# A change to a kernel

A Trainium2 kernel in raw Bass. Each change is traced through the code before it is run; then its result is given, and at the end why.

## The inputs

The reference program's inputs, by name, type and shape:

~~~text
x: float32 [2, 512, 128]
ctx_1024: float32 [2, 32, 128]
mask_BxS2_bk1: bool [2, 32]
mask_BxS2_bk0: bool [2, 32]
L0_xattn_Wq: float32 [128, 128]
L0_xattn_Wk: float32 [128, 128]
L0_xattn_Wv: float32 [128, 128]
L0_xattn_Wo: float32 [128, 128]
L0_ffn_gate_w: float32 [128, 8]
L0_ffn_sh_gate: float32 [128, 256]
L0_ffn_sh_up: float32 [128, 256]
L0_ffn_sh_down: float32 [256, 128]
L0_ffn_rt_gate: float32 [8, 128, 256]
L0_ffn_rt_up: float32 [8, 128, 256]
L0_ffn_rt_down: float32 [8, 256, 128]
L1_xattn_rms_scale: float32 [128]
L1_xattn_q_w: float32 [4, 128, 32]
L1_xattn_kv_w: float32 [2, 1, 128, 32]
L1_xattn_out_w: float32 [4, 32, 128]
L1_ffn_gate_w: float32 [128, 8]
L1_ffn_w1: float32 [8, 128, 512]
L1_ffn_b1: float32 [8, 512]
L1_ffn_w2: float32 [8, 512, 128]
L1_ffn_b2: float32 [8, 128]
~~~

## The kernel

This version passes the check below. Parts that the changes do not touch are left out, as marked.

~~~python
from contextlib import ExitStack
import numpy as np
import concourse.bass as bass
from concourse import mybir
ALU = mybir.AluOpType
ACT = mybir.ActivationFunctionType
F32 = mybir.dt.float32
F32R = mybir.dt.float32r
BF16 = mybir.dt.bfloat16
U8 = mybir.dt.uint8
U32 = mybir.dt.uint32
AX_X = mybir.AxisListType.X
P = 128
B, S, D = 2, 512, 128
T = S // P
SC = 32
H0, H1 = 16, 4
HD0, HD1 = D // H0, D // H1
E = 8
# ... lines 20 to 23 left out
U0 = E + 1
# ... lines 25 to 32 left out
ATT0 = dict(stats=0, normed=1, turned=2, scores01=2, sub01=3, scores23=3, sub23=4, sums=5, probs01=6, probs23=7,
            out=8, add=9, normed2=10, turned2=11, logits=11, route=12, _n=13)
ATT1 = dict(y=0, add_y=1, normed=2, turned=3, queries=3, rotate=4, scores=4, softmax=5, sums=6, probs=6, out=7,
            add=8, normed2=9, turned2=10, logits=10, route=11, weights=12, bias=13, _n=15)
BESIDE = {(0, 0): (0, 1), (0, 1): (2, 1), (1, 0): (2, 2)}
PA_ = dict(ctxT=0, wkT=64, wvT=192, wq=320, woT=448, bm0=576, bm0s=592, ident=608, _end=736)
PB_ = dict(qw=0, kw=128, vw=160, ow=192, rms=320, gate0=321, gate1=329, b1=337, bm1=369, bm1s=373,
           cosk=377, sink=409, iota=441, _end=449)
def two_moe_layers(nc, x, pack_a, pack_b, selectors, b2_rows, rope_q, ctx, masks, w0, w1, out):
    with ExitStack() as stack:
        def sb(name, shape, dt=F32):
            return stack.enter_context(nc.sbuf_tensor(name, shape, dt))
        def sem(name):
            return stack.enter_context(nc.semaphore(name))
        bank = [stack.enter_context(nc.psum_tensor(f"bank{i}", [P, 512], F32)) for i in range(8)]
        def tiles(ap):
            return ap.rearrange("p (t d) -> p t d", t=T)
        X = sb("X", [P, B, T, D])
# ... lines 51 to 57 left out
        ones1 = sb("ones1", [1, P], BF16)
# ... lines 59 to 62 left out
        VW0 = sb("VW0", [P, B, 4, D])
        zT = sb("zT", [P, S])
        Sc = sb("Sc", [P, T, H0, SC])
        PT = KVbd[:].rearrange("p k b h s -> p (k b h s)").rearrange("p (t c q) -> p t c q", t=T, c=4)
        mx0 = sb("mx0", [P, T, H0])
        sm0 = sb("sm0", [P, T, H0])
        rs0 = sb("rs0", [P, T, H0])
# ... lines 70 to 73 left out
        mn = sb("mn", [B * SC, D])
        mnT = sb("mnT", [P, B * SC])
# ... lines 76 to 84 left out
        VW1 = sb("VW1", [P, B, D])
        qr = sb("qr", [P, 2, S])
# ... lines 87 to 91 left out
        st = sb("st", [P, T, 6])
        mv = sb("mv", [P, T, 2])
        ve = sb("ve", [P, T])
# ... lines 95 to 101 stand in the diff
        top = sb("top", [P, T, 8])
        ix = sb("ix", [P, T, 8], U32)
# ... lines 104 to 112 left out
        cT16 = sb("cT16", [2 * E, B, S], F32R)
        selr = sb("selr", [2 * E, E, P], F32R)
        b2hi = sb("b2hi", [2 * E, D], F32R)
        b2lo = sb("b2lo", [2 * E, D], F32R)
        b2c = sb("b2c", [P, S])
# ... lines 118 to 128 left out
        hlo = sb("hlo", [P, HR, S], F32R)
        yT = sb("yT", [P, S])
# ... lines 131 to 133 left out
        acc = sb("acc", [P, S])
        ident = pa[:, PA_["ident"]:PA_["ident"] + P]
        def a_(name, n):
            return pa[:, PA_[name]:PA_[name] + n]
        def b_(name, n):
            return pb[:, PB_[name]:PB_[name] + n]
        def over_rows(ap, n):
            return ap.unsqueeze(1).to_broadcast([ap.shape[0], n, ap.shape[1]])
        def over_cols(ap, n):
            return ap.unsqueeze(2).to_broadcast([ap.shape[0], ap.shape[1], n])
        names = """pa_in pb_in sel_in b2_in rope_in ctx_in mask_in out_stored
            const_set maskb_set kv0_psum kbd0_set m0_psum m0_set vbd0_set vw0_psum vw0_set
            csq_set cve_set crs_set mn_set mnT_psum mnT_set rms1_set wts1_set kv1_psum kr_parts kr_set kvbd1_set
# ... lines 147 to 153 stand in the diff
            down0_done up_psum gelu_hi_set gelu_set hi1_set lo1_set down1_done cb_psum cbs_set ym_set acc_set
            accT_psum""".split()
        s = {n: sem(n) for n in names}
        x_in = [sem(f"x_in{g}") for g in range(B)]
        w_in = [sem(f"w_in{i}") for i in range(RAW)]
# ... lines 159 to 167 stand in the diff
            return 2 * C0 * ((n // E) * U0 + n % E + 2)
        def w1_free(e):
            units = min(U0, -(-(e + 1) * W1C // W0C))
# ... lines 171 to 176 stand in the diff
            if slot >= first and (slot - first) % every == 0:
                next(side, None)
        x_d = x.rearrange("b (p t) d -> b p (t d)", t=T)
        out_d = out.rearrange("b (p t) d -> b p (t d)", t=T)
# ... lines 181 to 189 stand in the diff
                    sp.dma_start(raw[:, w % RAW, 0:W0C], w0[w]).then_inc(w_in[w % RAW], 16)
                else:
                    sp.dma_start(raw[:, w % RAW, :], w1[w - U0]).then_inc(w_in[w % RAW], 16)
            for g in range(B):
                sp.wait_ge(s["x_updated"], x_count("o", g))
                sp.dma_start(out_d[g], X[:, g].rearrange("p t d -> p (t d)")).then_inc(s["out_stored"], 16)
            sp.wait_ge(s["out_stored"], 16 * B)
        @block.gpsimd
        def _(pool):
            nc.gpsimd.memset(neg_half[:], -0.5)
            nc.gpsimd.memset(ones1[:], 1.0).then_inc(s["const_set"], 1)
            pool.wait_ge(s["const_set"], 1)
            def power(stage, g):
                pool.wait_ge(s["ve_set"], ln_count(stage, g))
# ... lines 204 to 207 left out
            def weights_low(w):
                r = w % RAW
                if w < U0:
                    hi, lo, c = w0hi[:, w], w0lo[:, w], W0C
                    pool.wait_ge(s["w0hi_set"], w + 1)
                else:
                    hi, lo, c = w1hi[:, w - U0], w1lo[:, w - U0], W1C
                    pool.wait_ge(s["w1hi_set"], w - U0 + 1)
                pool.wait_ge(w_in[r], 16 * (w // RAW + 1))
                nc.gpsimd.tensor_tensor(lo, raw[:, r, 0:c], hi.bitcast(F32), ALU.subtract).then_inc(s["w_lo_set"], 1)
            def normalise0(g, t):
                pool.wait_ge(s["rs0_set"], g * T + t + 1)
                nc.gpsimd.tensor_tensor(Sc[:, t], Sc[:, t],
                                        over_cols(rs0[:, t], SC), ALU.mult).then_inc(s["p_norm"], 1)
            def attention0(g):
                for k in range(ATT0["_n"]):
                    if k == ATT0["stats"]:
                        power("a", g)
                    if k == ATT0["sums"]:
                        for t in range(T):
                            normalise0(g, t)
# ... lines 229 to 234 stand in the diff
            def attention1(g):
                for k in range(ATT1["_n"]):
                    if k == ATT1["add_y"]:
                        power("b", g)
                    if k == ATT1["rotate"]:
                        pool.wait_ge(s["q_sin"], g + 1)
                        nc.gpsimd.tensor_tensor(qr[:, 0], qr[:, 0], qr[:, 1], ALU.add).then_inc(s["q_set"], 1)
# ... lines 242 to 244 left out
                    if k == ATT1["add"]:
                        power("B", g)
                    yield
            def mask_x(n):
# ... lines 249 to 251 left out
                pool.wait_ge(s["ohs_set"], g + 1)
                if n >= 2:
                    pool.wait_ge(s["xmT_psum"], n - 1)
                nc.gpsimd.tensor_tensor(xm[:, n % 2], ZF[:, g], over_cols(ohs[:, g, :, e], D),
                                        ALU.mult).then_inc(s["xm_set"], 1)
            def add_y(n):
# ... lines 258 to 264 left out
                    pool.wait_ge(s["acc_set"], n)
                nc.gpsimd.tensor_tensor(acc[:], ym[:, n % 2], b2c[:] if e == 0 else acc[:],
# ... lines 267 to 275 stand in the diff
                    for c in range(C0):
                        tick(side, 0, g, u * C0 + c)
# ... lines 278 to 280 left out
                        if c == 1 and g == 0 and u + 3 < U0:
                            weights_low(u + 3)
                        if g == 1 and u * C0 + c in W1_AT0:
                            weights_low(U0 + W1_AT0[u * C0 + c])
            for g in range(B):
                side = attention1(1) if g == 0 else None
                for e in range(E):
                    for c in range(C1):
# ... lines 289 to 291 left out
                        if g == 0 and e * C1 + c in W1_AT1:
                            weights_low(U0 + W1_AT1[e * C1 + c])
            add_y(B * E - 1)
        @block.scalar
        def _(act):
            act.dma_start(pa[:], pack_a).then_inc(s["pa_in"], 16)
# ... lines 298 to 303 left out
            def copy(out_, in_):
                return nc.scalar.activation(out_, in_, ACT.Copy)
            def attention0(g):
                for k in range(ATT0["_n"]):
                    if k == ATT0["turned"]:
# ... lines 309 to 311 left out
                        copy(zT[:], bank[6][:]).then_inc(s["zaT_set"], 1)
                    if k == ATT0["sub23"]:
# ... lines 314 to 332 stand in the diff
                    if k == ATT0["route"]:
                        act.wait_ge(s["top_set"], T * r_count(0, g))
                        nc.scalar.activation(th[:], top[:, :, 0], ACT.Tanh, scale=0.5).then_inc(s["th_set"], 1)
                    if k == 1 and g == 1:
                        act.wait_ge(s["vw1_psum"], 1)
                        copy(VW1[:], bank[6][:, 0:B * D].rearrange("p (b d) -> p b d", b=B)).then_inc(s["vw1_set"], 1)
                    yield
            def attention1(g):
                for k in range(ATT1["_n"]):
                    if k == ATT1["y"]:
# ... lines 343 to 345 left out
                        copy(yT[:], bank[4][:]).then_inc(s["yT_set"], 1)
                    if k == ATT1["turned"]:
# ... lines 348 to 352 left out
                        copy(zT[:], bank[7][:]).then_inc(s["zaT_set"], 1)
# ... lines 354 to 362 left out
                    if k == ATT1["turned2"]:
                        act.wait_ge(s["zfT_psum"], r_count(1, g))
                        act.wait_ge(s["gu_psum"], 2 * (g * N0 + C0))
                        copy(zhi[:, g], bank[7][:]).then_inc(s["zhi_set"], 1)
                    if k == ATT1["route"]:
                        act.wait_ge(s["df_set"], g + 1)
                        nc.scalar.activation(th[:], df[:], ACT.Tanh, scale=0.5).then_inc(s["th_set"], 1)
                    if k == ATT1["weights"] + 1:
                        act.wait_ge(s["cT_psum"], g + 1)
                        copy(cT16[:, g], bank[7][0:2 * E, :]).then_inc(s["cT_set"], 1)
                    if k == ATT1["bias"] + 1:
# ... lines 374 to 376 left out
                        copy(b2c[:], bank[6][:]).then_inc(s["b2c_set"], 1)
                    yield
            def masked_high(n):
# ... lines 380 to 382 left out
                copy(xmhi[:, n % 2], bank[5][:]).then_inc(s["xmhi_set"], 1)
            def hidden_high(i):
# ... lines 385 to 387 left out
                copy(hhi[:, i % HR], h[:, i % HB]).then_inc(s["hhi_set"], 1)
            def weights1_high(e):
                w = U0 + e
                act.wait_ge(w_in[w % RAW], 16 * (w // RAW + 1))
                act.wait_ge(s["down0_done"], w1_free(e))
                copy(w1hi[:, e], raw[:, w % RAW, :]).then_inc(s["w1hi_set"], 1)
# ... lines 394 to 404 stand in the diff
                copy(b2hi[:], b2[:]).then_inc(s["b2hi_set"], 1)
            folded_keys(0)
            for _ in attention0(0):
                pass
            for g in range(B):
                side = attention1(0) if g else attention0(1)
                for u in range(U0):
                    for c in range(C0):
                        i = g * N0 + u * C0 + c
                        tick(side, 0, g, u * C0 + c)
                        act.wait_ge(s["gu_psum"], 2 * i + 1)
# ... lines 416 to 422 stand in the diff
                        if g == 1 and u * C0 + c in W1_AT0:
                            weights1_high(W1_AT0[u * C0 + c])
            hidden_high(B * N0 - 1)
            nc.scalar.preload_act_table(ACT.Gelu)
            for g in range(B):
                side = attention1(1) if g == 0 else None
                for e in range(E):
                    for c in range(C1):
# ... lines 431 to 446 left out
                        if c == 2:
# ... lines 448 to 451 left out
                            copy(cbs[:, n % 2], bank[5][:]).then_inc(s["cbs_set"], 1)
                        if g == 0 and e * C1 + c in W1_AT1:
                            weights1_high(W1_AT1[e * C1 + c])
# ... lines 455 to 463 stand in the diff
                    v.bn_aggr(mv[:, t], st[:, t]).then_inc(s["aggr_set"], 1)
                dve.wait_ge(s["aggr_set"], n * T)
                if stage == "b":
                    v.tensor_scalar(ve[:], mv[:, :, 1], 1.0 + RMS_EPS, RMS_EPS * LN_EPS, ALU.mult,
                                    ALU.add).then_inc(s["ve_set"], 1)
                else:
                    v.tensor_scalar(ve[:], mv[:, :, 1], LN_EPS, None, ALU.add).then_inc(s["ve_set"], 1)
            def normalise(stage, g, out_):
                dve.wait_ge(s["rstd_set"], ln_count(stage, g))
                for t in range(T):
                    last = v.tensor_scalar(out_[:, t], X[:, g, t], mv[:, t, 0:1], rstd[:, t:t + 1],
                                           ALU.subtract, ALU.mult)
                last.then_inc(s["za_set" if stage in "ab" else "zf_set"], 1)
            def setup0():
                dve.wait_ge(s["mask_in"], 16)
                for k, fill in enumerate((MASKED0, MASKED1)):
                    last = v.tensor_scalar(maskb[:, k], mask_u8[:, k], -1.0, fill, ALU.add, ALU.mult)
                last.then_inc(s["maskb_set"], 1)
                dve.wait_ge(s["kv0_psum"], 1)
                blocks_of_keys(0)
            def blocks_of_keys(b):
                v.tensor_tensor(Kbd[:, b], over_rows(bank[7][:, b * SC:(b + 1) * SC], H0),
                                over_cols(a_("bm0s", H0), SC), ALU.mult).then_inc(s["kbd0_set"], 1)
            def setup0_rest():
                blocks_of_keys(1)
                for b in range(B):
                    last = v.tensor_tensor(Vbd[:, b], over_rows(bank[7][:, (B + b) * SC:(B + b + 1) * SC], H0),
                                           over_cols(a_("bm0", H0), SC), ALU.mult)
                last.then_inc(s["vbd0_set"], 1)
            def setup1_weights():
                dve.wait_ge(s["ctx_in"], 16)
                v.tensor_tensor(csq[:], ctx_sb[:], ctx_sb[:], ALU.mult).then_inc(s["csq_set"], 1)
                dve.wait_ge(s["csq_set"], 1)
                v.reduce_sum(cms[:], csq[:], AX_X).then_inc(s["csq_set"], 1)
# ... lines 498 to 503 stand in the diff
                half = HD1 // 2
                v.tensor_scalar(wq1[:], q4, rms1[:], None, ALU.mult)
                v.tensor_scalar(wq1s[:, :, 0:half], q4[:, :, half:HD1], rms1[:], None, ALU.mult)
                v.tensor_scalar(wq1s[:, :, half:HD1], q4[:, :, 0:half], rms1[:], None, ALU.mult)
                kw = b_("kw", HD1)
                v.tensor_scalar(wk1[:], over_rows(kw, H1), rms1[:], None, ALU.mult)
                v.tensor_scalar(wk1s[:, :, 0:half], over_rows(kw[:, half:HD1], H1), rms1[:], None, ALU.mult)
                v.tensor_scalar(wk1s[:, :, half:HD1], over_rows(kw[:, 0:half], H1), rms1[:], None, ALU.mult)
                v.tensor_scalar(wv1[:], over_rows(b_("vw", HD1), H1), rms1[:], None,
# ... lines 513 to 519 stand in the diff
                v.tensor_tensor(kr[:, 2], kr[:, 0], kr[:, 1], ALU.add).then_inc(s["kr_set"], 1)
                for b in range(B):
                    v.tensor_tensor(Vbd1[:, b], over_rows(kv[:, 2, b], H1), over_cols(b_("bm1", H1), SC), ALU.mult)
                dve.wait_ge(s["kr_set"], 1)
                for b in range(B):
                    last = v.tensor_tensor(Kbd1[:, b], over_rows(kr[:, 2, b], H1), over_cols(b_("bm1s", H1), SC),
# ... lines 526 to 542 stand in the diff
                dve.wait_ge(s["lg_psum"], n)
                v.tensor_copy(lg[:], bank[6][:, 0:T * E].rearrange("p (t e) -> p t e", t=T)).then_inc(s["lg_set"], 1)
                dve.wait_ge(s["lg_set"], n)
                for t in range(T):
                    v.max(top[:, t], lg[:, t]).then_inc(s["top_set"], 1)
                for t in range(T):
                    dve.wait_ge(s["top_set"], (n - 1) * T + t + 1)
                    last = v.max_index(ix[:, t], top[:, t], lg[:, t])
                last.then_inc(s["ix_set"], 1)
                if layer:
                    v.tensor_tensor(df[:], top[:, :, 0], top[:, :, 1], ALU.subtract).then_inc(s["df_set"], 1)
                dve.wait_ge(s["ix_set"], n)
                v.tensor_copy(ixf[:], ix[:, :, 0:2]).then_inc(s["ixf_set"], 1)
                dve.wait_ge(s["ixf_set"], n)
                v.tensor_tensor(oh[:], over_rows(b_("iota", E), T), over_cols(ixf[:, :, 0], E),
                                ALU.is_equal).then_inc(s["oh_set"], 1)
# ... lines 559 to 570 stand in the diff
                        dve.wait_ge(x_in[g], 16)
                        statistics("a", g)
                        if g == 0:
                            setup0()
                    if k == ATT0["normed"]:
                        if g:
                            dve.wait_ge(s["zaT_psum"], g)
# ... lines 578 to 611 stand in the diff
                        route(0, g)
                        dve.wait_ge(s["th_set"], r_count(0, g))
                        v.tensor_scalar(sc[:, :, 0], th[:], 0.5, 0.5, ALU.mult, ALU.add).then_inc(s["sc_set"], 1)
# ... lines 615 to 622 stand in the diff
                    if k == ATT1["add_y"]:
                        dve.wait_ge(s["yT_psum"], g + 1)
                        add_x(g, bank[6][:])
                        dve.wait_ge(s["x_updated"], x_count("f", g))
                        statistics("b", g)
# ... lines 628 to 638 left out
                    if k == ATT1["softmax"]:
                        dve.wait_ge(s["l1_psum"], g + 1)
                        logits = bank[6][:].rearrange("p (n s) -> p n s", s=SC)
                        v.reduce_max(mx1[:], logits, AX_X).then_inc(s["mx1_set"], 1)
# ... lines 643 to 645 left out
                        v.tensor_tensor(S1[:], logits, over_cols(mx1[:], SC), ALU.subtract).then_inc(s["s1_sub"], 1)
                    if k == ATT1["sums"]:
                        dve.wait_ge(s["s1_exp"], g + 1)
                        v.reduce_sum(sm1[:], S1[:], AX_X).then_inc(s["sm1_set"], 1)
                        dve.wait_ge(s["sm1_set"], g + 1)
                        v.reciprocal(rs1[:], sm1[:]).then_inc(s["rs1_set"], 1)
# ... lines 652 to 686 left out
            def masked_low(n):
# ... lines 688 to 690 left out
                v.tensor_tensor(xmlo[:, n % 2], bank[5][:], xmhi[:, n % 2].bitcast(F32),
                                ALU.subtract).then_inc(s["xmlo_set"], 1)
            def hidden_low(i):
# ... lines 694 to 696 left out
                v.tensor_tensor(hlo[:, i % HR], h[:, i % HB], hhi[:, i % HR].bitcast(F32),
                                ALU.subtract).then_inc(s["hlo_set"], 1)
            for _ in attention0(0):
                pass
            dve.wait_ge(s["b2hi_set"], 1)
            v.tensor_tensor(b2lo[:], b2[:], b2hi[:].bitcast(F32),
                            ALU.subtract).then_inc(s["b2lo_set"], 1)
            for g in range(B):
                side = attention1(0) if g else attention0(1)
                for u in range(U0):
                    for c in range(C0):
                        i = g * N0 + u * C0 + c
                        tick(side, 0, g, u * C0 + c)
                        if c == 0 and g == 0 and u + 3 < U0:
# ... lines 711 to 713 left out
                        if i >= HB:
                            dve.wait_ge(s["hhi_set"], i - HB + 1)
# ... lines 716 to 722 stand in the diff
            hidden_low(B * N0 - 1)
            def weigh_y(n):
# ... lines 725 to 729 left out
            for g in range(B):
                side = attention1(1) if g == 0 else None
                for e in range(E):
                    for c in range(C1):
# ... lines 734 to 745 left out
                        v.tensor_tensor(hlo[:, j % HR], h[:, j % HB], hhi[:, j % HR].bitcast(F32),
                                        ALU.subtract).then_inc(s["lo1_set"], 1)
# ... lines 748 to 754 left out
        def _(pe):
            mm, tr = nc.tensor.matmul, nc.tensor.transpose
            def product(out_, hi, lo, xhi, xlo, start, stop):
                mm(out_, hi, xhi, start=start, stop=False)
                mm(out_, hi, xlo, start=False, stop=False)
                return mm(out_, lo, xhi, start=False, stop=stop)
            def transpose_tiles(dst, src):
                for t in range(T):
# ... lines 763 to 792 stand in the diff
                    if k == 0 and g == 1:
                        pe.wait_ge(s["kvbd1_set"], 1)
                        pe.wait_ge(s["lg_set"], 1)
                        for b in range(B):
                            last = mm(bank[6][:, b * D:(b + 1) * D], Vbd1[:, b].rearrange("p h s -> p (h s)"),
                                      b_("ow", D), start=True, stop=True)
                        last.then_inc(s["vw1_psum"], 1)
                    if k == ATT0["normed"]:
# ... lines 801 to 803 left out
                        transpose_tiles(bank[6], ZA).then_inc(s["zaT_psum"], 1)
                    if k == ATT0["scores01"]:
# ... lines 806 to 812 stand in the diff
                        scores0(g, 1)
                    if k == ATT0["scores23"]:
# ... lines 815 to 819 left out
                    if k == ATT0["probs01"]:
                        transpose_probs0(g, 0)
# ... lines 822 to 836 stand in the diff
                        pe.wait_ge(s["zf_set"], r_count(0, g))
                        transpose_tiles(bank[7], ZF[:, g]).then_inc(s["zfT_psum"], 1)
                    if k == ATT0["logits"]:
                        logits(0, g)
                    yield
            def setup0_keys():
                pe.wait_ge(s["pa_in"], 16)
                mm(bank[7][:, 0:B * SC], a_("wkT", D), a_("ctxT", B * SC), start=True, stop=True)
                mm(bank[7][:, B * SC:2 * B * SC], a_("wvT", D), a_("ctxT", B * SC), start=True,
                   stop=True).then_inc(s["kv0_psum"], 1)
                fold_keys(0)
            def fold_keys(b):
                pe.wait_ge(s["kbd0_set"], b + 1)
                mm(bank[b][:], a_("wq", D), Kbd[:, b].rearrange("p h s -> p (h s)"), start=True,
                   stop=True).then_inc(s["m0_psum"], 1)
            def fold_values():
                pe.wait_ge(s["vbd0_set"], 1)
                for b in range(B):
                    for c in range(4):
                        last = mm(bank[2 + b][:, c * D:(c + 1) * D],
                                  Vbd[:, b, 4 * c:4 * c + 4].rearrange("p h s -> p (h s)"), a_("woT", D),
                                  start=True, stop=True)
# ... lines 859 to 869 stand in the diff
                for k in range(ATT1["_n"]):
                    if k == ATT1["y"]:
# ... lines 872 to 874 left out
                        else:
                            pe.wait_ge(s["lg_set"], B)
                        for t in range(T):
                            last = tr(bank[6][:, t * P:(t + 1) * P], yT[:, t * P:(t + 1) * P], ident)
                        last.then_inc(s["yT_psum"], 1)
# ... lines 880 to 882 left out
                    if k == ATT1["queries"]:
                        pe.wait_ge(s["zaT_set"], B + g + 1)
                        pe.wait_ge(s["x_updated"], x_count("f", g))
                        mm(bank[6][:], wq1[:].rearrange("p h d -> p (h d)"), zT[:], start=True,
# ... lines 887 to 889 left out
                    if k == ATT1["scores"]:
                        pe.wait_ge(s["q_set"], g + 1)
                        for t in range(T):
# ... lines 893 to 895 left out
                            last = mm(o, ones1[:], over_rows(maskb[:, 1, g * SC:(g + 1) * SC], H1), start=False,
                                      stop=True)
                        last.then_inc(s["l1_psum"], 1)
                    if k == ATT1["probs"]:
                        pe.wait_ge(s["p1_norm"], g + 1)
                        for t in range(T):
                            last = tr(bank[7][:, t * P:(t + 1) * P],
                                      S1[:, t * H1:(t + 1) * H1].rearrange("p h s -> p (h s)"), ident)
                        last.then_inc(s["p1T_psum"], 1)
                    if k == ATT1["out"]:
                        pe.wait_ge(s["p1T_set"], g + 1)
                        for t in range(T):
                            last = mm(bank[6][:, t * D:(t + 1) * D], P1T[:, t], VW1[:, g], start=True, stop=True)
                        last.then_inc(s["o1_psum"], 1)
                    if k == ATT1["normed2"]:
                        pe.wait_ge(s["zf_set"], r_count(1, g))
                        transpose_tiles(bank[7], ZF[:, g]).then_inc(s["zfT_psum"], 1)
                    if k == ATT1["logits"]:
                        logits(1, g)
                    if k == ATT1["weights"]:
                        pe.wait_ge(s["c16_set"], g + 1)
                        pe.wait_ge(s["zlo_set"], r_count(1, g))
                        for t in range(T):
                            last = tr(bank[7][0:2 * E, t * P:(t + 1) * P], c16[:, t].bitcast(F32), ident)
                        last.then_inc(s["cT_psum"], 1)
                    if k == ATT1["bias"]:
                        pe.wait_ge(s["cT_set"], g + 1)
                        pe.wait_ge(s["b2lo_set"], 1)
                        mm(bank[6][:], b2hi[:], cT16[:, g], start=True, stop=False)
                        mm(bank[6][:], b2lo[:], cT16[:, g], start=False, stop=True).then_inc(s["b2_psum"], 1)
                    yield
            def transpose_sum(g):
# ... lines 928 to 930 left out
                else:
                    pe.wait_ge(s["x_updated"], x_count("o", 0))
                for t in range(T):
                    last = tr(bank[6][:, t * P:(t + 1) * P], acc[:, t * P:(t + 1) * P], ident)
                last.then_inc(s["accT_psum"], 1)
            def transpose_masked(n):
# ... lines 937 to 942 stand in the diff
                u, c = divmod(r, C0)
                pe.wait_ge(s["hlo_set"], i + 1)
                if r == 0 and g:
                    pe.wait_ge(s["yT_set"], g)
                o = 2 * I0 + c * D
                product(bank[4][:], w0hi[:, u, o:o + D], w0lo[:, u, o:o + D], hhi[:, i % HR], hlo[:, i % HR],
                        r == 0, r == N0 - 1).then_inc(s["down0_done"], 1)
            def down1(j):
                n, c = divmod(j, C1)
                pe.wait_ge(s["lo1_set"], j + 1)
                if c == 0:
                    if n >= 2:
                        pe.wait_ge(s["ym_set"], n - 1)
                    elif n == 1:
                        pe.wait_ge(s["yT_set"], B)
                o = F1 + c * D
# ... lines 959 to 964 stand in the diff
            pe.wait_ge(s["m0_set"], B)
            pe.wait_ge(s["vw0_set"], B)
            for g in range(B):
                side = attention1(0) if g else attention0(1)
                for u in range(U0):
                    for c in range(C0):
# ... lines 971 to 975 left out
                        elif c == 0:
                            pe.wait_ge(s["zlo_set"], g + 1)
                        n = g * E + u - 1
# ... lines 979 to 991 stand in the diff
                        tick(side, 0, g, u * C0 + c)
            for g in range(B):
                side = attention1(1) if g == 0 else None
                for e in range(E):
                    for c in range(C1):
                        j = g * N1 + e * C1 + c
                        n = g * E + e
                        if c == 0 and g == 0:
                            pe.wait_ge(s["w_lo_set"], U0 + e + 1)
                        if c == 0 and e == 0:
                            pe.wait_ge(s["zlo_set"], r_count(1, g))
# ... lines 1003 to 1008 left out
                        product(bank[j % 3][:], w1hi[:, e, c * P:(c + 1) * P], w1lo[:, e, c * P:(c + 1) * P], zhi[:, g],
                                zlo[:, g], True, True).then_inc(s["up_psum"], 1)
# ... lines 1011 to 1081 left out
~~~

## The check

Each version is built for the chip and then run in the instruction-level simulator with its race detector on. The run must end, and the outputs must be finite and agree with the reference within bounds. A version can fail by a data race, a semaphore race, a deadlock, NaN or inf, wrong values, a read of memory that it has not written, or a refusal by the build. The simulator fills memory that was never written with NaN and refuses most reads of bytes that still belong to an earlier tile. The race detector takes semaphore waits and drains, with what follows from them, as order. Queue order serves between TensorE's matmuls and transposes, except in the row-tile case below; on another engine it does not order a compute instruction's write after an earlier compute instruction's read, whatever the distance. It also counts as data races, when nothing orders them, two engines on one PSUM bank and 32-partition quadrant, reads included; two matmuls from different row tiles of one tiling mode into one bank and quadrant; and two Pool instructions in which different Q7 cores both read or both write the same 16 partitions, the cores being counted from each operand's start partition. A wait on an engine's compute instruction covers its earlier compute instructions. Most reads of SBUF or PSUM bytes last written under another tensor's name are refused, padding included.

## Change 1, to the kernel above

~~~diff
--- before.py
+++ after.py
@@ -95,7 +95,7 @@
         rstd = sb("rstd", [P, T])
         ZA = sb("ZA", [P, T, D])
         ZF = sb("ZF", [P, B, T, D])
-        zF32 = sb("zF32", [P, S])
+        gates = sb("gates", [P, 2, 2 * E], F32R)
         zhi = sb("zhi", [P, B, S], F32R)
         zlo = sb("zlo", [P, B, S], F32R)
         lg = sb("lg", [P, T, E])
@@ -147,7 +147,7 @@
             vw1_psum vw1_set sel_set b2hi_set b2lo_set
             stats_set aggr_set ve_set rstd_set za_set zf_set x_updated
             zaT_psum zaT_set s_psum mx0_set s_sub s_exp sm0_set rs0_set p_norm pT_psum pT_set o_psum
-            zfT_psum zhi_set zlo_set zF32_set lg_psum lg_set top_set ix_set ixf_set oh_set th_set sc_set ohs_set
+            zfT_psum zhi_set zlo_set gates_hi_set gates_set lg_psum lg_set top_set ix_set ixf_set oh_set th_set sc_set ohs_set
             yT_set yT_psum q_psum q_sin q_set l1_psum mx1_set s1_sub s1_exp sm1_set rs1_set p1_norm p1T_psum
             p1T_set o1_psum df_set sc1_set oh2_set ohw_set cmb_set c16hi_set c16_set cT_psum cT_set b2_psum b2c_set
             w0hi_set w1hi_set w_lo_set xm_set xmT_psum xmhi_set xmlo_set gu_psum silu_set h_set hhi_set hlo_set
@@ -159,9 +159,13 @@
         X_ORDER = [("a", 0), ("a", 1), ("f", 0), ("b", 0), ("f", 1), ("b", 1), ("o", 0), ("o", 1)]
         LN_ORDER = [("a", 0), ("A", 0), ("a", 1), ("A", 1), ("b", 0), ("B", 0), ("b", 1), ("B", 1)]
         def x_count(stage, g):
-            return X_ORDER.index((stage, g)) + 1
+            return T * (X_ORDER.index((stage, g)) + 1)
         def ln_count(stage, g):
             return LN_ORDER.index((stage, g)) + 1
+        def scores_bank(g, t):
+            return bank[6 + t % 2 if g else 4 + t]
+        def out_tile(g, t):
+            return (bank[6] if g else bank[t])[:, t * D:(t + 1) * D]
         def r_count(layer, g):
             return layer * B + g + 1
         def gu_after(n):
@@ -171,6 +175,8 @@
             return N0 + units * C0
         W1_AT0 = {w1_free(e) - N0 + LAG0 + 1: e for e in range(E) if w1_free(e) - N0 + LAG0 + 1 < N0}
         W1_AT1 = {3 + 2 * k: e for k, e in enumerate(sorted(set(range(E)) - set(W1_AT0.values())))}
+        def turns_masked(g, u, c):
+            return u + 1 < U0 and c == (1 if g == u == 0 else 0)
         def tick(side, layer, g, slot, behind=0):
             first, every = BESIDE.get((layer, g), (slot + 1, 1))
             first += behind if every > 1 else 0
@@ -181,9 +187,11 @@
         block = stack.enter_context(nc.Block())
         @block.sync
         def _(sp):
-            for g in range(B):
-                sp.dma_start(X[:, g].rearrange("p t d -> p (t d)"), x_d[g]).then_inc(x_in[g], 16)
+            sp.dma_start(X[:, 0].rearrange("p t d -> p (t d)"), x_d[0]).then_inc(x_in[0], 16)
+            sp.wait_ge(s["pa_in"], 16)
             for w in range(U0 + E):
+                if w == 2:
+                    sp.dma_start(X[:, 1].rearrange("p t d -> p (t d)"), x_d[1]).then_inc(x_in[1], 16)
                 if w >= RAW:
                     sp.wait_ge(s["w_lo_set"], w - RAW + 1)
                 if w < U0:
@@ -229,6 +237,7 @@
                         if g == 0:
                             weights_low(0)
                             context_power()
+                            weights_low(1)
                     if k == ATT0["add"]:
                         power("A", g)
                     yield
@@ -267,9 +276,8 @@
                                         ALU.add).then_inc(s["acc_set"], 1)
             for _ in attention0(0):
                 pass
-            weights_low(1)
+            weights_low(2)
             mask_x(0)
-            weights_low(2)
             for g in range(B):
                 side = attention1(0) if g else attention0(1)
                 for u in range(U0):
@@ -314,19 +322,22 @@
                         for t in range(T):
                             act.wait_ge(s["s_sub"], g * T + t + 1)
                             nc.scalar.activation(Sc[:, t], Sc[:, t], ACT.Exp).then_inc(s["s_exp"], 1)
-                        if g == 0:
-                            setup_later()
-                        nc.scalar.preload_act_table(ACT.Silu)
+                        if g:
+                            nc.scalar.preload_act_table(ACT.Silu)
+                        else:
+                            setup_products()
                     for kk, t0 in ((ATT0["probs01"] + 1, 0), (ATT0["probs23"] + 1, 2)):
                         if k == kk:
                             for t in (t0, t0 + 1):
                                 act.wait_ge(s["pT_psum"], g * T + t + 1)
                                 if g and t == 0:
-                                    act.wait_ge(s["o_psum"], g)
-                                copy(PT[:, t], tiles(bank[6 + t % 2][:])).then_inc(s["pT_set"], 1)
+                                    act.wait_ge(s["o_psum"], g * T)
+                                copy(PT[:, t], tiles(scores_bank(g, t)[:])).then_inc(s["pT_set"], 1)
                     if k == ATT0["add"] and g == 0:
                         act.wait_ge(s["mnT_psum"], 1)
-                        copy(mnT[:], bank[0][:, 0:B * SC]).then_inc(s["mnT_set"], 1)
+                        copy(mnT[:], bank[4][:, 0:B * SC]).then_inc(s["mnT_set"], 1)
+                        nc.scalar.preload_act_table(ACT.Silu)
+                        setup_later()
                     if k == ATT0["turned2"]:
                         act.wait_ge(s["zfT_psum"], r_count(0, g))
                         copy(zhi[:, g], bank[7][:]).then_inc(s["zhi_set"], 1)
@@ -394,11 +405,12 @@
             def folded_keys(b):
                 act.wait_ge(s["m0_psum"], b + 1)
                 copy(M0[:, b], bank[b][:]).then_inc(s["m0_set"], 1)
-            def setup_later():
+            def setup_products():
                 for b in range(B):
                     act.wait_ge(s["vw0_psum"], b + 1)
                     copy(VW0[:, b], tiles(bank[2 + b][:])).then_inc(s["vw0_set"], 1)
                 folded_keys(1)
+            def setup_later():
                 act.wait_ge(s["sel_in"], 16)
                 copy(selr[:].rearrange("k e p -> k (e p)"), sel).then_inc(s["sel_set"], 1)
                 act.wait_ge(s["b2_in"], 16)
@@ -416,7 +428,7 @@
                         if i >= 2:
                             act.wait_ge(s["h_set"], i - 1)
                         nc.scalar.activation(sg[:, i % 2], bank[2 * (i % 2)][:], ACT.Silu).then_inc(s["silu_set"], 1)
-                        if c == 0 and u + 1 < U0:
+                        if turns_masked(g, u, c):
                             masked_high(g * E + u)
                         if i:
                             hidden_high(i - 1)
@@ -455,9 +467,14 @@
         @block.vector
         def _(dve):
             v = nc.vector
-            def statistics(stage, g):
+            def statistics(stage, g, added=False):
                 n = ln_count(stage, g)
                 for t in range(T):
+                    if added:
+                        dve.wait_ge(s["o_psum"], g * T + t + 1)
+                        v.tensor_tensor(X[:, g, t], X[:, g, t], out_tile(g, t),
+                                        ALU.add).then_inc(s["x_updated"], 1)
+                        dve.wait_ge(s["x_updated"], x_count("a", g) - T + t + 1)
                     v.bn_stats(st[:, t], X[:, g, t]).then_inc(s["stats_set"], 1)
                 for t in range(T):
                     dve.wait_ge(s["stats_set"], (n - 1) * T + t + 1)
@@ -498,6 +515,10 @@
                 dve.wait_ge(s["csq_set"], 2)
                 v.tensor_scalar(cve[:], cms[:], 1.0 / D, RMS_EPS, ALU.mult, ALU.add).then_inc(s["cve_set"], 1)
                 dve.wait_ge(s["pb_in"], 16)
+                v.tensor_copy(gates[:, 0], b_("gate0", 2 * E)).then_inc(s["gates_hi_set"], 1)
+                dve.wait_ge(s["gates_hi_set"], 1)
+                v.tensor_tensor(gates[:, 1], b_("gate0", 2 * E), gates[:, 0].bitcast(F32),
+                                ALU.subtract).then_inc(s["gates_set"], 1)
                 v.tensor_scalar(rms1[:], b_("rms", 1), 1.0, None, ALU.add).then_inc(s["rms1_set"], 1)
                 dve.wait_ge(s["rms1_set"], 1)
                 q4 = b_("qw", P).rearrange("p (h d) -> p h d", h=H1)
@@ -513,7 +534,7 @@
                                 ALU.mult).then_inc(s["wts1_set"], 1)
             def setup1_keys():
                 dve.wait_ge(s["kv1_psum"], 1)
-                kv = bank[2][:, 0:3 * B * SC].rearrange("p (k b s) -> p k b s", k=3, b=B)
+                kv = bank[5][:, 0:3 * B * SC].rearrange("p (k b s) -> p k b s", k=3, b=B)
                 v.tensor_tensor(kr[:, 0], kv[:, 0], over_rows(b_("cosk", SC), B), ALU.mult)
                 v.tensor_tensor(kr[:, 1], kv[:, 1], over_rows(b_("sink", SC), B), ALU.mult).then_inc(s["kr_parts"], 1)
                 dve.wait_ge(s["kr_parts"], 1)
@@ -526,17 +547,13 @@
                                            ALU.mult)
                 last.then_inc(s["kvbd1_set"], 1)
             def add_x(g, src):
-                v.tensor_tensor(X[:, g], X[:, g], tiles(src), ALU.add).then_inc(s["x_updated"], 1)
+                v.tensor_tensor(X[:, g], X[:, g], tiles(src), ALU.add).then_inc(s["x_updated"], T)
             def weights_high(w):
                 dve.wait_ge(w_in[w % RAW], 16 * (w // RAW + 1))
                 v.tensor_copy(w0hi[:, w], raw[:, w % RAW, 0:W0C]).then_inc(s["w0hi_set"], 1)
             def split_rows(layer, g):
                 n = r_count(layer, g)
-                dve.wait_ge(s["zfT_psum"], n)
-                if n > 1:
-                    dve.wait_ge(s["lg_psum"], n - 1)
                 dve.wait_ge(s["zhi_set"], n)
-                v.tensor_copy(zF32[:], bank[7][:]).then_inc(s["zF32_set"], 1)
                 v.tensor_tensor(zlo[:, g], bank[7][:], zhi[:, g].bitcast(F32), ALU.subtract).then_inc(s["zlo_set"], 1)
             def route(layer, g):
                 n = r_count(layer, g)
@@ -559,12 +576,20 @@
             def less_maximum0(g, t):
                 n = g * T + t
                 dve.wait_ge(s["s_psum"], n + 1)
-                scores = bank[6 + t % 2][:].rearrange("p (h s) -> p h s", h=H0)
+                scores = scores_bank(g, t)[:].rearrange("p (h s) -> p h s", h=H0)
                 v.reduce_max(mx0[:, t], scores, AX_X).then_inc(s["mx0_set"], 1)
                 dve.wait_ge(s["mx0_set"], n + 1)
                 if g:
                     dve.wait_ge(s["pT_psum"], (g - 1) * T + t + 1)
                 v.tensor_tensor(Sc[:, t], scores, over_cols(mx0[:, t], SC), ALU.subtract).then_inc(s["s_sub"], 1)
+            def sums0(g, t):
+                n = g * T + t
+                dve.wait_ge(s["s_exp"], n + 1)
+                v.reduce_sum(sm0[:, t], Sc[:, t], AX_X).then_inc(s["sm0_set"], 1)
+                dve.wait_ge(s["sm0_set"], n + 1)
+                if g:
+                    dve.wait_ge(s["p_norm"], (g - 1) * T + t + 1)
+                v.reciprocal(rs0[:, t], sm0[:, t]).then_inc(s["rs0_set"], 1)
             def attention0(g):
                 for k in range(ATT0["_n"]):
                     if k == ATT0["stats"]:
@@ -578,34 +603,36 @@
                         normalise("a", g, ZA)
                         if g == 0:
                             setup0_rest()
-                    for kk, t0 in ((ATT0["sub01"], 0), (ATT0["sub23"], 2)):
-                        if k == kk:
-                            less_maximum0(g, t0)
-                            less_maximum0(g, t0 + 1)
+                    if k == ATT0["sub01"]:
+                        less_maximum0(g, 0)
+                        less_maximum0(g, 1)
+                    if k == ATT0["sub23"]:
+                        less_maximum0(g, 2)
+                        if g == 0:
+                            sums0(g, 0)
+                        less_maximum0(g, 3)
                     if k == ATT0["sums"]:
-                        for t in range(T):
-                            n = g * T + t
-                            dve.wait_ge(s["s_exp"], n + 1)
-                            v.reduce_sum(sm0[:, t], Sc[:, t], AX_X).then_inc(s["sm0_set"], 1)
-                            dve.wait_ge(s["sm0_set"], n + 1)
-                            if g:
-                                dve.wait_ge(s["p_norm"], (g - 1) * T + t + 1)
-                            v.reciprocal(rs0[:, t], sm0[:, t]).then_inc(s["rs0_set"], 1)
+                        for t in range(0 if g else 1, T):
+                            sums0(g, t)
                         if g == 0:
                             weights_high(0)
                             setup1_weights()
                             weights_high(1)
                             weights_high(2)
                     if k == ATT0["add"]:
-                        dve.wait_ge(s["o_psum"], g + 1)
-                        add_x(g, bank[6][:])
-                        dve.wait_ge(s["x_updated"], x_count("a", g))
-                        statistics("A", g)
                         if g == 0:
                             dve.wait_ge(s["crs_set"], 1)
                             v.tensor_scalar(mn[:], ctx_sb[:], crs[:], None, ALU.mult).then_inc(s["mn_set"], 1)
+                            statistics("A", g, added=True)
+                        else:
+                            dve.wait_ge(s["o_psum"], (g + 1) * T)
+                            add_x(g, bank[6][:])
+                            dve.wait_ge(s["x_updated"], x_count("a", g))
+                            statistics("A", g)
                     if k == ATT0["normed2"]:
                         normalise("A", g, ZF[:, g])
+                        if g == 0:
+                            setup1_keys()
                     if k == ATT0["turned2"]:
                         split_rows(0, g)
                     if k == ATT0["route"]:
@@ -615,8 +642,6 @@
                         dve.wait_ge(s["sc_set"], g + 1)
                         dve.wait_ge(s["oh_set"], r_count(0, g))
                         v.tensor_tensor(ohs[:, g], oh[:], over_cols(sc[:, :, 0], E), ALU.mult).then_inc(s["ohs_set"], 1)
-                        if g == 0:
-                            setup1_keys()
                     yield
             def attention1(g):
                 for k in range(ATT1["_n"]):
@@ -716,7 +741,7 @@
                             dve.wait_ge(s["hlo_set"], i - HB + 1)
                         v.tensor_tensor(h[:, i % HB], sg[:, i % 2], bank[2 * (i % 2) + 1][:],
                                         ALU.mult).then_inc(s["h_set"], 1)
-                        if c == 0 and u + 1 < U0:
+                        if turns_masked(g, u, c):
                             masked_low(g * E + u)
                         if i:
                             hidden_low(i - 1)
@@ -763,30 +788,47 @@
                     last = tr(dst[:, t * P:(t + 1) * P], src[:, t], ident)
                 return last
             def scores0(g, t):
-                if t >= 2:
+                if g and t >= 2:
                     pe.wait_ge(s["s_sub"], g * T + t - 1)
+                elif g == 0 and t == 3:
+                    pe.wait_ge(s["vbd0_set"], 1)
                 elif g and t == 1:
                     pe.wait_ge(s["zlo_set"], g)
-                o = bank[6 + t % 2][:]
+                o = scores_bank(g, t)[:]
                 mm(o, zT[:, t * P:(t + 1) * P], M0[:, g], start=True, stop=False)
                 mm(o, ones1[:], over_rows(maskb[:, 0, g * SC:(g + 1) * SC], H0), start=False,
                    stop=True).then_inc(s["s_psum"], 1)
             def transpose_probs0(g, t):
                 pe.wait_ge(s["p_norm"], g * T + t + 1)
-                if t < 2:
+                if t < 2 or g == 0:
                     pe.wait_ge(s["s_sub"], g * T + T)
                 else:
                     pe.wait_ge(s["pT_set"], g * T + t - 1)
                 for c in range(4):
-                    last = tr(bank[6 + t % 2][:, c * P:(c + 1) * P], Sc[:, t, 4 * c:4 * c + 4].rearrange("p h s -> p (h s)"), ident)
+                    last = tr(scores_bank(g, t)[:, c * P:(c + 1) * P], Sc[:, t, 4 * c:4 * c + 4].rearrange("p h s -> p (h s)"), ident)
                 last.then_inc(s["pT_psum"], 1)
+            def output0(g, t):
+                pe.wait_ge(s["vw0_set"], B)
+                pe.wait_ge(s["m0_set"], B)
+                pe.wait_ge(s["pT_set"], g * T + t + 1)
+                if g and t == 0:
+                    pe.wait_ge(s["pT_set"], (g + 1) * T)
+                for c in range(4):
+                    last = mm(out_tile(g, t), PT[:, t, c], VW0[:, g, c], start=(c == 0),
+                              stop=(c == 3))
+                last.then_inc(s["o_psum"], 1)
             def logits(layer, g):
                 n = r_count(layer, g)
-                pe.wait_ge(s["zF32_set"], n)
+                pe.wait_ge(s["zlo_set"], n)
+                pe.wait_ge(s["gates_set"], 1)
                 pe.wait_ge(s["x_updated"], x_count("b" if layer else "a", g))
+                ghi, glo = (gates[:, k, layer * E:(layer + 1) * E] for k in range(2))
                 for t in range(T):
-                    last = mm(bank[6][:, t * E:(t + 1) * E], zF32[:, t * P:(t + 1) * P],
-                              b_("gate1" if layer else "gate0", E), start=True, stop=True)
+                    hi, lo = (z[:, g, t * P:(t + 1) * P] for z in (zhi, zlo))
+                    o = bank[6][:, t * E:(t + 1) * E]
+                    mm(o, hi, ghi, start=True, stop=False)
+                    mm(o, hi, glo, start=False, stop=False)
+                    last = mm(o, lo, ghi, start=False, stop=True)
                 last.then_inc(s["lg_psum"], 1)
             def attention0(g):
                 for k in range(ATT0["_n"]):
@@ -806,7 +848,6 @@
                         pe.wait_ge(s["zaT_set"], g + 1)
                         if g == 0:
                             pe.wait_ge(s["m0_set"], 1)
-                            pe.wait_ge(s["vbd0_set"], 1)
                             pe.wait_ge(s["maskb_set"], 1)
                             pe.wait_ge(s["const_set"], 1)
                         scores0(g, 0)
@@ -822,15 +863,12 @@
                         transpose_probs0(g, 1)
                     if k == ATT0["probs23"]:
                         transpose_probs0(g, 2)
+                        if g == 0:
+                            output0(g, 0)
                         transpose_probs0(g, 3)
                     if k == ATT0["out"]:
-                        pe.wait_ge(s["vw0_set"], B)
-                        pe.wait_ge(s["pT_set"], (g + 1) * T)
-                        for t in range(T):
-                            for c in range(4):
-                                last = mm(bank[6][:, t * D:(t + 1) * D], PT[:, t, c], VW0[:, g, c], start=(c == 0),
-                                          stop=(c == 3))
-                        last.then_inc(s["o_psum"], 1)
+                        for t in range(0 if g else 1, T):
+                            output0(g, t)
                         if g == 0:
                             context1()
                     if k == ATT0["normed2"]:
@@ -859,11 +897,11 @@
                     last.then_inc(s["vw0_psum"], 1)
             def context1():
                 pe.wait_ge(s["mn_set"], 1)
-                tr(bank[0][:, 0:B * SC], mn[:], ident[0:B * SC, 0:B * SC]).then_inc(s["mnT_psum"], 1)
+                tr(bank[4][:, 0:B * SC], mn[:], ident[0:B * SC, 0:B * SC]).then_inc(s["mnT_psum"], 1)
                 pe.wait_ge(s["mnT_set"], 1)
                 pe.wait_ge(s["wts1_set"], 1)
                 for k, w in enumerate((wk1, wk1s, wv1)):
-                    last = mm(bank[2][:, k * B * SC:(k + 1) * B * SC], w[:].rearrange("p h d -> p (h d)"), mnT[:],
+                    last = mm(bank[5][:, k * B * SC:(k + 1) * B * SC], w[:].rearrange("p h d -> p (h d)"), mnT[:],
                               start=True, stop=True)
                 last.then_inc(s["kv1_psum"], 1)
             def attention1(g):
@@ -937,6 +975,8 @@
                 pe.wait_ge(s["xm_set"], n + 1)
                 if n:
                     pe.wait_ge(s["xmlo_set"], n)
+                else:
+                    pe.wait_ge(s["kvbd1_set"], 1)
                 transpose_tiles(bank[5], xm[:, n % 2]).then_inc(s["xmT_psum"], 1)
             def down0(i):
                 g, r = divmod(i, N0)
@@ -959,6 +999,9 @@
                 e = n % E
                 product(bank[3 + n % 2][:], w1hi[:, e, o:o + D], w1lo[:, e, o:o + D], hhi[:, j % HR], hlo[:, j % HR],
                         c == 0, c == C1 - 1).then_inc(s["down1_done"], 1)
+            pe.wait_ge(s["const_set"], 1)
+            for _ in range(8):
+                mm(bank[5][:], ones1[:], over_rows(ones1[:], T), start=True, stop=True)
             setup0_keys()
             for _ in attention0(0):
                 pass
@@ -979,13 +1022,11 @@
                         xhi, xlo = (zhi[:, g], zlo[:, g]) if u == 0 else (xmhi[:, n % 2], xmlo[:, n % 2])
                         if i >= 2:
                             pe.wait_ge(s["h_set"], i - 1)
-                        elif i == 1:
-                            pe.wait_ge(s["kvbd1_set"], 1)
                         for k in range(2):
                             o = k * I0 + c * P
                             product(bank[2 * (i % 2) + k][:], w0hi[:, u, o:o + P], w0lo[:, u, o:o + P], xhi, xlo, True,
                                     True).then_inc(s["gu_psum"], 1)
-                        if c == 0 and u + 1 < U0:
+                        if turns_masked(g, u, c):
                             transpose_masked(g * E + u)
                         if i >= LAG0:
                             down0(i - LAG0)
~~~

### Trace

1. The diff, in order.
 - `zF32` (2048 bytes) leaves and `gates` [P,2,16] F32R (128 bytes) enters; its semaphores become `gates_hi_set`, `gates_set`.
 - `x_count` is scaled by T=4. `scores_bank` gives banks 4..7 for g=0 and 6,7 for g=1. `out_tile` gives bank t for g=0 and bank 6 for g=1.
 - `turns_masked` moves the first masked transpose from slot 0 to slot 1.
 - SP waits `pa_in` and issues X[:,1] at w=2.
 - Pool runs `weights_low(1)` inside attention0(0) and `weights_low(2)` before `mask_x(0)`.
 - ACT: `setup_later` is split in two, the `o_psum` wait is scaled, PT comes from the new banks, and mnT comes from bank 4.
 - DVE: adds per tile, fills `gates`, reads kv from bank 5, drops waits in `split_rows`, adds `sums0`, and runs `setup1_keys` earlier.
 - PE: new waits in `scores0`, `output0`, three-product logits, context in banks 4 and 5, eight warm-up matmuls, and the `kvbd1_set` wait moved.

2. `gates`. `v.tensor_copy(gates[:, 0], b_("gate0", 2 * E))` takes columns 321..336, which are exactly gate0 and gate1, after `pb_in`. The low half waits `gates_hi_set` 1. `logits` waits `gates_set` 1, so both halves have been written. Slice layer*E gives 0..7 or 8..15. The matmul pairs F32R with F32R, K=128, 128 output rows and 8 columns, as legal as the expert products.

3. Do the four logits groups in bank 6 spoil each other? Each runs start=True, False, False, and ends before the next begins. The Trainium skill (PSUM page) says a first matmul clears bits over the bank but leaves data, so finished groups keep their sums. Only lo·lo is dropped, near fp32 rounding. A top-1 flip would need a near tie; it is possible but unlikely.

4. `split_rows` keeps only `zhi_set` n. For layer 0, ACT waits `zfT_psum` n before the copy that increments it, so bank 7 is complete. The old `lg_psum` wait protected `zF32`, now gone. In layer 1, could zhi or zlo be overwritten while still read? ACT waits `gu_psum` 2*(g*N0+C0), after the u=0 products of g and, in PE order, after logits(0,g). DVE follows through `zhi_set`.

5. `x_updated`. For g=0, statistics("A") increments by 1 four times and waits 4-4+t+1 = 1,2,3,4. All other printed updates use `add_x` with +4: ("a",1) gives 8, ("f",0) 12, ("o",1) 32. SP waits 28 and 32. Only DVE increments it in printed code. Is +4 from a compute instruction legal? The skill overview speaks of compute semaphores stepping by 1, while the DMA page describes larger completion increments only for DMA. No printed tool message refuses it, so a small doubt remains. An ordinary add to a semaphore gives consistent counts.

6. Scores, g=0. t=0 goes to bank 4 (no reader), and t=1 to bank 5 (warm-up only, same queue). t=2 goes to bank 6: ACT's zT read ended at `zaT_set` 1, waited before scores01. t=3 goes to bank 7: DVE reads kv0 there until Vbd is built, closed by `pe.wait_ge(s["vbd0_set"], 1)`. Keys blocks precede that increment on DVE. DVE reaches it in slot normed, waiting on nothing from scores.

7. Transposes of probabilities, g=0, each wait `s_sub` 4, so every scores read, reduce_max included, is over. For g=1, t=2 waits `pT_set` 5 and t=3 waits 6, matching the alternating banks.

8. PT overlays Kbd and Vbd. Are they still being read? ACT executes `setup_products()` first, waiting `vw0_psum` 1,2 and `m0_psum` 2, which end every fold. For g=1 the copy waits `o_psum` 4, all of g=0's outputs.

9. `output0`, g=0. Banks 0 and 1 held M0, banks 2 and 3 VW0; `m0_set` 2 and `vw0_set` 2 end the ACT reads. t=0 runs between transposes 2 and 3 and waits `pT_set` 1, which needs only transpose 0. No cycle. DVE adds tile t from bank t while PE writes bank t+1, so there is no bank conflict. For g=1, t=0 waits `pT_set` 8, so bank 6 is released, and DVE adds only after `o_psum` 8.

10. DVE's early `sums0(0, 0)` stands between less_maximum 2 and 3. It waits `s_exp` 1; ACT's first Exp waits `s_sub` 1, already issued. The later loop starts at t=1, so `sm0_set` and `rs0_set` count 1..4 once. For g=1, `sm0` is rewritten after `s_exp`, which follows `s_sub`, whose instruction waited `pT_psum`, which followed `p_norm` and the old reciprocal. The write after read is ordered.

11. X tile adds. Was normalise("a")'s read of X and mv on DVE finished? za_set leads to zaT_psum, zT and `s_psum`, which DVE waited for. bn_stats of tile t waits the add. PE's logits wait `x_updated` 4 before bank 6 and later banks 0..3 are reused.

12. Context. mnT goes to bank 4, whose PT copy ended by `pT_set` 4; kv1 goes to bank 5 likewise. DVE issues `mn` before it waits for outputs. PE waits `mn_set`, `mnT_set`, `wts1_set`; ACT supplies mnT at add. DVE then waits `kv1_psum` in normed2, after zf_set is issued. No ring of waits appears. down0(0) writes bank 4 after `mnT_set`.

13. The removed i==1 wait protected bank 2. Bank 2's last reader is now DVE's out_tile add, covered by step 11. Bank 5's reader is `setup1_keys`, and `transpose_masked(0)` waits `kvbd1_set`, whose instruction follows all PSUM reads.

14. Slot 1. PE does gu(1), then the masked transpose; ACT does silu(1), then masked_high; DVE does h(1), then masked_low. The test `c == (1 if g == u == 0 else 0)` fires once per u up to U0-2, as `c == 1` appears in Pool's loop. `mask_x(0)` precedes Pool's loop, so `xm_set` 1 arrives. u=1 comes after all of u=0, so n=0 is turned in time; the wait at lines 971 to 975 is left out.

15. DMAs and weights. SP's `pa_in` comes from ACT's first DMA. At w=2, X[:,1] is issued before any `w_lo_set` wait at that trip, so no ring. `weights_low(1)` waits `w0hi_set` 2, which DVE issues after `setup1_weights`. DVE needs `crs_set` only afterwards, and Pool's `context_power()` stands before `weights_low(1)`. Low order is still 0,1,2,3.

16. Warm-up: `ones1` [1,128] with moving [1,4,128] gives [128,512], one bank, both bf16, after `const_set` 1. `setup_later` on ACT still precedes DVE's `b2hi_set` wait. The storage behind `sel` is left out; the printed code shows no writer that conflicts.

17. Forecast: no ordering fault follows from the printed lines. The riskiest access is scores tile 3 into bank 7, closed by the `vbd0_set` wait; next is PT over KVbd, closed by the `vw0_psum` and `m0_psum` waits in `setup_products`. Residual doubts are the increment of 4 and lines left out. The version should pass.

Verdict before the run: it passes the check (chance of passing: 84 in 100).

### Result

The version passed the check.

## Why change 1 passed

A near version failed with a data race:

~~~text
PsumBankConflict: PSUM bank conflict (core 0): DVE READ(bank0) and the earlier PE WRITE(bank0) both use PSUM bank 0, partitions 0-31, and nothing orders them: the earlier instruction is PE instruction #64 and engine DVE is only synchronized with PE instructions through #48.
Prior Instruction I-2230 :  PE Matmult out=[dt.float32@bank0_set+384:[[512, 128], [1, 128]]] in=[dt.float32@VW0_set+384:[[1024, 128], [1, 128]], dt.float32@KVbd_set+1920:[[2048, 128], [1, 128]]] start_tensor_calc=False stop_tensor_calc=True tile_size=(128, 128) tile_position=(0, 0)  update:S[o_psum]++1
[cut]
~~~

From that version to this one (the hunks that bear on the fault; 5 others are left out):

~~~diff
--- before.py
+++ after.py
@@ -165,6 +165,6 @@
         def scores_bank(g, t):
             return bank[6 + t % 2 if g else 4 + t]
-        def out_bank(g):
-            return bank[6 if g else 0]
+        def out_tile(g, t):
+            return (bank[6] if g else bank[t])[:, t * D:(t + 1) * D]
         def r_count(layer, g):
             return layer * B + g + 1
@@ -468,10 +468,10 @@
         def _(dve):
             v = nc.vector
-            def statistics(stage, g, added=None):
+            def statistics(stage, g, added=False):
                 n = ln_count(stage, g)
                 for t in range(T):
-                    if added is not None:
+                    if added:
                         dve.wait_ge(s["o_psum"], g * T + t + 1)
-                        v.tensor_tensor(X[:, g, t], X[:, g, t], tiles(added)[:, t],
+                        v.tensor_tensor(X[:, g, t], X[:, g, t], out_tile(g, t),
                                         ALU.add).then_inc(s["x_updated"], 1)
                         dve.wait_ge(s["x_updated"], x_count("a", g) - T + t + 1)
@@ -624,8 +624,8 @@
                             dve.wait_ge(s["crs_set"], 1)
                             v.tensor_scalar(mn[:], ctx_sb[:], crs[:], None, ALU.mult).then_inc(s["mn_set"], 1)
-                            statistics("A", g, added=out_bank(g)[:])
+                            statistics("A", g, added=True)
                         else:
                             dve.wait_ge(s["o_psum"], (g + 1) * T)
-                            add_x(g, out_bank(g)[:])
+                            add_x(g, bank[6][:])
                             dve.wait_ge(s["x_updated"], x_count("a", g))
                             statistics("A", g)
@@ -810,10 +810,10 @@
             def output0(g, t):
                 pe.wait_ge(s["vw0_set"], B)
-                pe.wait_ge(s["m0_set"], 1)
+                pe.wait_ge(s["m0_set"], B)
                 pe.wait_ge(s["pT_set"], g * T + t + 1)
                 if g and t == 0:
                     pe.wait_ge(s["pT_set"], (g + 1) * T)
                 for c in range(4):
-                    last = mm(out_bank(g)[:, t * D:(t + 1) * D], PT[:, t, c], VW0[:, g, c], start=(c == 0),
+                    last = mm(out_tile(g, t), PT[:, t, c], VW0[:, g, c], start=(c == 0),
                               stop=(c == 3))
                 last.then_inc(s["o_psum"], 1)
~~~

The weakest place is the overlap of DVE's tile adds with PE's output matmuls for g=0. DVE starts adding after `dve.wait_ge(s["o_psum"], g * T + t + 1)`, while PE may still be writing later tiles. What keeps this right is `(bank[6] if g else bank[t])[:, t * D:(t + 1) * D]`: tile t has bank t to itself, and its count shows that its four matmuls are done.

The near version used `bank[6 if g else 0]`, so all four tiles shared bank 0 at disjoint columns. Its message names PE #64, a write at `bank0_set+384` from `KVbd_set+1920`. That is t=3, c=3, since 3*512+384=1920. DVE was synchronized only through PE #48. The message does not say which tile DVE read; it is likely tile 0, one of the adds that wait for fewer than four increments.

The deciding rule is that two engines must not use one PSUM bank and 32-partition quadrant unordered, even at different columns. The message states it, and the Trainium skill's PSUM page gives it as a real hardware collision. With outputs now in banks 1 to 3, `m0_set` is awaited to `B`, and the context products move to banks 4 and 5, guarded by `pT_set` and, for the later masked transpose, `kvbd1_set`.

For g=1, all tiles share bank 6, but DVE waits `(g + 1) * T` = 8 first.

The trace in hindsight. The forecast was right. Step 9 decided it: it tested the pair that the near version's message names, gave each g=0 tile its own bank, and counted 8 for g=1. Steps 11 to 13 followed the bank moves through context and the removed `i==1` wait. 

Step 17 ranked scores tile 3 in bank 7 as the riskiest access, where the near run points to the output banks.

The pass settles, for the check only, step 5's doubt about the increment of 4 and step 3's about a top-1 flip on the test inputs. Steps 14 and 16 leaned in part on left-out lines, those before the gate and up products and the storage behind `sel`, and said so.

To carry over. When a change lets a consumer on another engine start on each tile as it is finished, check that the tiles still being written lie in other PSUM banks, since disjoint columns of one bank do not separate the engines. Then follow every earlier and later user of the banks that the new placement takes.
